# Two-layer graph network: edge attention with feed-forward, then relational message passing

A Trainium2 kernel in raw Bass, and a series of changes to it. Each change is traced through the code, then its result is given.

The kernel runs as a sequence of blocks: node projections, an edge pass for attention, a dense middle block, an edge pass for messages, and a final normalisation. Dense blocks loop over 5 chunks of 5 tiles with 125 nodes each, and edge passes loop over windows of 128 destination rows, with gathers by Pool and sums by PE. `ps` holds eight PSUM banks: in the middle block, banks 0 and 1 hold transposes and the self-loop product, banks 2 and 3 hidden products and messages, banks 4 and 5 the `feed` sums, and banks 6 and 7 messages. Each engine runs its own stream, and within a block every order between engines is a counted semaphore, often started at a positive value to give a two-slot buffer its lead.

## The inputs

The reference program's inputs, by name, type and shape:

~~~text
x: float32 [3125, 256]
src: int32 [50000]
dst: int32 [50000]
edge_type_8: int32 [50000]
L0_gnn_Wqkv: float32 [256, 768]
L0_gnn_bqkv: float32 [768]
L0_gnn_ln_attn_g: float32 [256]
L0_gnn_ln_attn_b: float32 [256]
L0_gnn_ln_res_g: float32 [256]
L0_gnn_ln_res_b: float32 [256]
L0_gnn_W_in: float32 [256, 1024]
L0_gnn_b_in: float32 [1024]
L0_gnn_W_out: float32 [1024, 256]
L0_gnn_b_out: float32 [256]
L1_gnn_basis: float32 [4, 256, 256]
L1_gnn_comp: float32 [8, 4]
L1_gnn_loop_w: float32 [256, 256]
L1_gnn_h_bias: float32 [256]
L1_gnn_ln_gamma: float32 [256]
L1_gnn_ln_beta: float32 [256]
~~~

## The kernel

This version passes the check below. Parts that the changes do not touch are left out, as marked.

~~~python
import concourse.bass as bass
from concourse import mybir
from contextlib import ExitStack
FP32 = mybir.dt.float32
BF16 = mybir.dt.bfloat16
I32 = mybir.dt.int32
I16 = mybir.dt.int16
ALU = mybir.AluOpType
ACT = mybir.ActivationFunctionType
AX = mybir.AxisListType
RMAX = bass.bass_isa.ReduceOp.max
N, D = 3125, 256
E = 50000
H = 8
DH = D // H
FF = 4 * D
R, NB = 8, 4
EPS = 1e-5
SCALE = float(D) ** -0.5
P = 125
NBLK = N // P
CH = 5
NCH = NBLK // CH
T = 8
PAIRS = T // 2
GE = P * T
G = E // GE
WIN = 128
NWIN = -(-N // WIN)
VMAX = G * NWIN
AWORDS = 21600
KW = D + H
AW = D + H
NPAD = N + 3 * P
TINY = 1e-37
class Steps:
    def __init__(self, eng, sem):
        self.eng, self.sem, self.n, self.base = eng, sem, 0, 0
    def did(self, ins):
        self.n += 1
        return ins.then_inc(self.sem, 1)
    def loop(self, i, per):
        self.per, self.first, self.i = per, self.n, i
        self.base = i * per
# ... lines 45 to 48 left out
    def wait(self):
        self.eng.wait_ge(self.sem, self.base + self.n)
def program(nc, x, src, dst, edge_type, Wqkv, bqkv, ga, ba, gr, br, W_in, b_in, W_out, b_out,
            basis, comp, loop_w, h_bias, gamma, beta, out):
    qv_tab = nc.dram_tensor("qv_tab", (N, 2 * D), FP32).ap()
    k_tab = nc.dram_tensor("k_tab", (NPAD, 3 * KW), BF16).ap()
    dst16 = nc.dram_tensor("dst16", (G, GE), I16).ap()
    bounds = nc.dram_tensor("bounds", (G, 2), FP32).ap()
    att = nc.dram_tensor("att", (NPAD, AW), FP32).ap()
    rel = nc.dram_tensor("rel", (NPAD, D), FP32).ap()
    h_all = nc.dram_tensor("h_all", (N * R, D), FP32).ap()
# ... lines 60 to 62 left out
    with ctx:
        def sb(name, shape, dt=FP32):
            return ctx.enter_context(nc.sbuf_tensor(name, shape, dt))
        def sem(name):
            return ctx.enter_context(nc.semaphore(name))
        ps = ctx.enter_context(nc.psum_tensor("ps", [128, 8, 512], FP32))
# ... lines 69 to 107 left out
        A = sb("arena", [128, AWORDS])
# ... lines 109 to 128 left out
        with nc.Block() as block:
# ... lines 130 to 155 left out
            def _(sp):
# ... lines 157 to 166 left out
                for n, a in enumerate((ga, ba, gr, br)):
                    sp.dma_start(cols[:, n, :], a.rearrange("(k p) -> p k", p=128),
                                 allow_slow_non_contiguous=True).then_inc(s_w, 16)
                sp.dma_start(bin_[:, :], b_in.rearrange("(k p) -> p k", p=128),
                             allow_slow_non_contiguous=True).then_inc(s_w2, 16)
                for n, a in enumerate((b_out, h_bias, gamma, beta)):
                    sp.dma_start(rowb[:, n, :], a.partition_broadcast(P)).then_inc(s_w2, 16)
                sp.dma_start(cmpb[:, :], comp.rearrange("r b -> (r b)").partition_broadcast(128)).then_inc(s_w2, 16)
                sp.dma_start(base, basis.rearrange("b (k p) o -> p b k o", p=128)).then_inc(s_w2, 16)
                sp.dma_start(wloop[:, :, :], loop_w.rearrange("(k p) n -> p k n", p=128)).then_inc(s_w2, 16)
                sp.dma_start(win[:, :, :], W_in.rearrange("(k p) n -> p k n", p=128)).then_inc(s_w2, 16)
                sp.dma_start(wout[:, :, :], W_out.rearrange("(k p) n -> p k n", p=128)).then_inc(s_w2, 16)
# ... lines 179 to 206 left out
            def _(pool):
                own = Steps(pool, sem("pre_pool"))
                nc.gpsimd.iota(wof[:, 1:VMAX + 1].rearrange("p (w g) -> p w g", g=G), pattern=[[WIN, NWIN], [0, G]],
                               base=0, channel_multiplier=0).then_inc(s_const, 1)
                nc.gpsimd.iota(gof[:, :].rearrange("p (w g) -> p w g", g=G), pattern=[[0, NWIN], [1, G]],
                               base=0, channel_multiplier=0).then_inc(s_const, 1)
                nc.gpsimd.iota(iotai[:, :], pattern=[[1, 128]], base=0, channel_multiplier=0).then_inc(s_const, 1)
                nc.gpsimd.iota(trips[:, :], pattern=[[0, 1]], base=0, channel_multiplier=1).then_inc(s_const, 1)
                nc.gpsimd.memset(wof[:, 0:1], 0).then_inc(s_const, 1)
                nc.gpsimd.memset(nmx[:, :], 0.0).then_inc(s_const, 1)
                nc.gpsimd.memset(zero, 0.0).then_inc(zeroed, 1)
                nc.gpsimd.memset(kst[:, :, :, D:KW], 0.0).then_inc(zeroed, 1)
                pool.wait_ge(s_w2, 16 * 10)
                for r in range(R):
                    w = wrel[:, :, r * D:(r + 1) * D]
                    own.did(nc.gpsimd.tensor_scalar(w, base[:, 0, :, :], cmpb[:, r * NB:r * NB + 1], None, ALU.mult))
                for n in range(1, NB):
                    for half in range(2):
                        relations = range(half * R // 2, (half + 1) * R // 2)
                        for r in relations:
                            own.did(nc.gpsimd.tensor_scalar(wtmp[:, r % 4, :, :], base[:, n, :, :],
                                                            cmpb[:, r * NB + n:r * NB + n + 1], None, ALU.mult))
                        own.wait()
                        for r in relations:
                            w = wrel[:, :, r * D:(r + 1) * D]
                            own.did(nc.gpsimd.tensor_tensor(w, w, wtmp[:, r % 4, :, :], ALU.add))
                        own.wait()
                own.wait()
                pool.wait_ge(nmax_in, 1)
                nc.gpsimd.partition_all_reduce(nmr[:, :], nmx[:, :], 128, RMAX).then_inc(nmax_back, 1)
            @block.scalar
            def _(act):
                act.wait_ge(s_x, 16)
                act.wait_ge(s_w, 16 * 10)
                with act.Fori(0, NCH) as i:
                    act.wait_ge(var_ready, 2 * i + 1)
                    nc.scalar.activation(rs[:, :], rs[:, :], ACT.Sqrt).then_inc(dev_ready, 1)
                    act.wait_ge(st_ready, i + 1)
                    for j in range(CH):
                        o = (i * CH + j) * D
                        nc.scalar.activation(hs[:, bass.ds(o, D)], xs[:, bass.ds(o, D)], ACT.Relu,
                                             bias=nm[:, j:j + 1], scale=rs[:, j:j + 1]).then_inc(h_ready, 1)
                    act.wait_ge(var_ready, 2 * i + 2)
                    nc.scalar.activation(rsb[:, :], rsb[:, :], ACT.Sqrt).then_inc(dev_ready, 1)
                    for j in range(CH + 2):
                        b = i * CH + j
                        if j < CH:
                            act.wait_ge(hT_in_psum, 2 * b + 2)
                            for k in range(2):
                                nc.scalar.activation(hT[:, j, k, :], ps[:, j % 2, k * P:k * P + P], ACT.Identity,
                                                     bias=cols[:, 1, k:k + 1], scale=cols[:, 0, k:k + 1]).then_inc(hT_ready, 1)
                        if 1 <= j <= CH:
                            act.wait_ge(qkv_taken, 2 * b + 10)
                            nc.scalar.activation(kst[:, j - 1, 0, 0:D], kf[:, j - 1, :], ACT.Copy).then_inc(kh_ready, 1)
                            nc.scalar.activation(sq[:, j - 1, 0:D], qvst[:, j - 1, 0:D], ACT.Square).then_inc(sq_ready, 1)
                            nc.scalar.activation(sq[:, j - 1, D:2 * D], kf[:, j - 1, :], ACT.Square).then_inc(sq_ready, 1)
                        if j >= 2:
                            act.wait_ge(r1_ready, b - 1)
                            nc.scalar.activation(kst[:, j - 2, 1, 0:D], r1[:, j - 2, :], ACT.Copy).then_inc(km_ready, 1)
                act.wait_ge(var_ready, 2 * NCH + 1)
                nc.scalar.activation(nbias[:, :], nbias[:, :], ACT.Sqrt, scale=SCALE * SCALE).then_inc(dev_ready, 1)
            @block.tensor
            def _(pe):
                pe.wait_ge(s_w, 16 * 10)
                pe.wait_ge(ident_ready, 1)
                def turn(b, j):
                    pe.wait_ge(hn_ready, b + 1)
                    for k in range(2):
                        nc.tensor.transpose(ps[:, j % 2, k * P:k * P + P], hn[:, j, k * 128:k * 128 + 128],
                                            ident[0:P, 0:P]).then_inc(hT_in_psum, 1)
                def project(b, j):
                    pe.wait_ge(hT_ready, 2 * b + 2)
                    pe.wait_ge(qkv_taken, 2 * b + (10 if j == 0 else 6 if j == 1 else 8))
                    for c, bank, n in ((0, 2 + j % 2, 2 * D), (2 * D, 4 + j % 2, D)):
                        for k in range(2):
                            last = nc.tensor.matmul(ps[0:P, bank, 0:n], hT[:, j, k, :], wq[:, k, c:c + n],
                                                    start=(k == 0), stop=(k == 1))
                    last.then_inc(qkv_ready, 1)
                with pe.Fori(0, NCH) as i:
                    for j in range(CH + 1):
                        if j < CH:
                            turn(i * CH + j, j)
                        if j >= 1:
                            project(i * CH + j - 1, j - 1)
            @block.vector
            def _(dve):
# ... lines 293 to 310 left out
                with dve.Fori(0, NCH) as i:
                    own.loop(i, 4 * CH + 2)
                    def stats(tile, st, m, r, n, done):
# ... lines 314 to 321 left out
                        own.wait()
                        nc.vector.tensor_scalar(r[:, :], m[:, :, 1], EPS, None, ALU.add).then_inc(var_ready, 1)
                        dve.wait_ge(dev_ready, 2 * i + n + 1)
                        own.did(nc.vector.reciprocal(r[:, :], r[:, :]))
                        own.wait()
                    def x_(j):
                        return xs[:, bass.ds((i * CH + j) * D, D)]
# ... lines 329 to 337 left out
                    for j in range(CH + 3):
                        b = i * CH + j
                        if j < CH:
                            dve.wait_ge(qkv_ready, b + 1)
                            dve.wait_ge(stored, b + 1)
                            nc.vector.tensor_tensor(qvst[:, j, :], ps[0:P, 2 + j % 2, :], bq[:, 0:2 * D],
                                                    ALU.add).then_inc(qkv_taken, 1)
                            nc.vector.tensor_tensor(kf[:, j, :], ps[0:P, 4 + j % 2, 0:D], bq[:, 2 * D:3 * D],
                                                    ALU.add).then_inc(qkv_taken, 1)
                        if 1 <= j <= CH:
                            dve.wait_ge(kh_ready, b)
# ... lines 349 to 351 left out
                            nc.vector.tensor_reduce(nrm[:, bass.ds(b - 1, 1), :].rearrange("p o h -> p (o h)"),
                                                    sq[:, j - 1, :].rearrange("p (h d) -> p h d", d=DH),
                                                    AX.X, ALU.add).then_inc(sq_used, 1)
                        if 3 <= j:
                            dve.wait_ge(km_ready, b - 2)
# ... lines 357 to 395 left out
        with nc.Block() as block:
# ... lines 397 to 402 left out
            car = cut([2, WIN])
            osum = cut([2, AW])
            sco = cut([T, H], parts=P)
            idx = cut([2, T], I32, parts=P)
# ... lines 407 to 416 left out
            def seen(v, j, ahead):
                return PAIRS * v + j + 1 + ahead
            SCORES_AHEAD = 4
            EXP_AHEAD = 4
            WEIGHTED_AHEAD = 4
            SUMMED_AHEAD = 8
            KEYS_AHEAD = 8
            IND_AHEAD = 4
            def trip_count(eng):
                return eng.value_load(trips[0:1, 0:1], min_val=G // 2, max_val=VMAX // 2)
            @block.sync
            def _(sp):
                nt = trip_count(sp)
                sp.sem_inc(att_stored, 1)
                sp.wait_ge(zeros, 1)
                def store(v, u):
                    sp.wait_ge(osum_ready, v + 5)
                    sp.nop(nofuse=True)
                    sp.wait_ge(att_out, 16 * (v + 2))
                    sp.nop(nofuse=True)
                    sp.sem_inc(att_stored, 1)
                    w = sp.value_load(wof[0:1, bass.ds(v + 1, 1)], min_val=0, max_val=N - 1)
                    sp.dma_start(att[bass.ds(w, WIN), :], osum[:, u, :]).then_inc(att_out, 16)
                sp.dma_start(att[0:WIN, :], osum[:, 0, :]).then_inc(att_out, 16)
                with sp.Fori(0, nt) as i:
                    for u in range(2):
                        v = 2 * i + u
                        w = sp.value_load(wof[0:1, bass.ds(v + 1, 1)], min_val=0, max_val=N - 1)
                        g = sp.value_load(gof[0:1, bass.ds(v, 1)], min_val=0, max_val=G - 1)
                        sp.wait_ge(k_ready, seen(v - 2, 3, KEYS_AHEAD))
                        sp.nop(nofuse=True)
                        sp.dma_start(kwin[:, u, :], k_tab[bass.ds(w, WIN), :]).then_inc(kwin_in[u], 16)
                        sp.wait_ge(indT_ready, v + 1)
                        sp.nop(nofuse=True)
                        sp.dma_start(drow[:, u, :], dst16[bass.ds(g, 1), :].rearrange("o e -> (o e)").partition_broadcast(128)
                                     ).then_inc(drow_in[u], 16)
                        store(v - 1, 1 - u)
                store(2 * nt - 1, 1)
                sp.wait_ge(att_out, 32 * nt + 32)
                sp.nop(nofuse=True)
            @block.gpsimd
            def _(pool):
                nt = trip_count(pool)
                with pool.Fori(0, nt) as i:
                    for u in range(2):
                        v = 2 * i + u
                        g = pool.value_load(gof[0:1, bass.ds(v, 1)], min_val=0, max_val=G - 1)
                        pool.wait_ge(agg_done, seen(v - 2, 3, SUMMED_AHEAD))
                        nc.gpsimd.tensor_copy(idx[:, u, :], srcs[:, bass.ds(g * T, T)]).then_inc(idx_ready, 1)
                        pool.wait_ge(idx_ready, v + 1)
                        for t in range(T):
                            if t % 2 == 0:
                                pool.wait_ge(agg_done, seen(v - 1, t // 2, SUMMED_AHEAD))
                                pool.nop(nofuse=True)
                            pool.indirect_dma_start(
                                out=rowbuf[:, t, 0:2 * D], out_offset=None, in_=qv_tab,
                                in_offset=bass.IndirectOffsetOnAxis(ap=idx[:, u, t:t + 1], axis=0)).then_inc(row_in[t], 16)
            @block.scalar
            def _(act):
# ... lines 476 to 480 left out
                def take(v, u):
                    act.wait_ge(win_done, v + 2)
                    act.wait_ge(att_stored, v + 2)
                    nc.scalar.activation(osum[:, u, :], ps[:, 6 + u, 0:AW], ACT.Copy).then_inc(osum_ready, 1)
                with act.Fori(0, nt) as i:
                    for u in range(2):
# ... lines 487 to 506 left out
            def _(pe):
# ... lines 508 to 511 left out
                def turn(v, u, half):
                    pe.wait_ge(ind_ready, 2 * v + half + 1 + IND_AHEAD - 2)
                    tiles = indT[:, u, :].rearrange("p (e t) -> p t e", t=T)
                    for t in range(4):
                        last = nc.tensor.transpose(ps[0:P, 4 + half, t * WIN // 2:(t + 1) * WIN // 2].bitcast(BF16),
                                                   tiles[:, 4 * half + t, :], identb[:, :])
                    last.then_inc(turn_ready, 1)
                def keys(i, v, u, j):
                    if j == 0:
# ... lines 521 to 523 left out
                    for t in (2 * j, 2 * j + 1):
                        for c in range(3):
                            last = nc.tensor.matmul(ps[0:P, t % 4, 0:KW], tiles[:, t, :], kwin[:, u, c * KW:(c + 1) * KW],
                                                    start=(c == 0), stop=(c == 2))
                    last.then_inc(k_ready, 1)
                def add_up(v, u, j):
                    pe.wait_ge(w_ready, seen(v, j, WEIGHTED_AHEAD))
# ... lines 531 to 533 left out
                    for t in (2 * j, 2 * j + 1):
                        last = nc.tensor.matmul(ps[:, 6 + u, 0:AW], ind[:, u, t, :], rowbuf[:, t, D:2 * D + H],
                                                start=(t == 0), stop=False)
                    last.then_inc(agg_done, 1)
                def carry(v, u):
                    pe.wait_ge(osum_ready, v + 4)
                    pe.wait_ge(car_ready, v + 2)
                    nc.tensor.matmul(ps[:, 6 + u, 0:AW], car[:, u, :], osum[:, 1 - u, :], start=False, stop=True).then_inc(win_done, 1)
                add_up(-1, 1, 0)
                add_up(-1, 1, 1)
# ... lines 544 to 562 left out
            def _(dve):
# ... lines 564 to 574 left out
                with dve.Fori(0, nt) as i:
                    own.loop(i, 2 * 2 * PAIRS)
                    for u in range(2):
# ... lines 578 to 588 left out
                        for j in range(PAIRS):
# ... lines 590 to 606 left out
                            nc.vector.tensor_tensor(sco[:, 2 * j:2 * j + 2, :], sco[:, 2 * j:2 * j + 2, :],
                                                    ps[0:P, bank:bank + 2, D:KW], ALU.subtract).then_inc(k_used, 1)
                dve.wait_ge(exp_done, seen(2 * nt - 1, 3, EXP_AHEAD))
                b = rowbuf[:, 2 * PAIRS - 2:2 * PAIRS, :]
# ... lines 611 to 613 left out
        with nc.Block() as block:
# ... lines 615 to 634 left out
            PARTS = ((0, 3 * P), (3 * P, 2 * P))
            NPROD = FF // 128 * len(PARTS)
            hall_v = h_all.rearrange("(n r) d -> n (r d)", r=R)
            def rsqrt(own, var, r, t):
# ... lines 639 to 642 left out
                for _ in range(3):
# ... lines 644 to 646 left out
                    own.wait()
                    own.did(nc.vector.tensor_scalar(t, t, -0.5, 1.5, ALU.mult, ALU.add))
                    own.wait()
                    own.did(nc.vector.tensor_tensor(r, r, t, ALU.mult))
                    own.wait()
            MID_STEPS = 2 + CH + 2 * CH + 1 + 14 + CH * (3 + 14)
            @block.sync
            def _(sp):
                for c in range(NCH):
                    sp.dma_start(sums[:, c * CH:(c + 1) * CH, :],
                                 att[c * CH * P:(c + 1) * CH * P, :].rearrange("(b p) d -> p b d", p=P)).then_inc(att_in, 16)
                    sp.wait_ge(att_in, 16 * c + 16)
                with sp.Fori(0, NCH) as i:
                    for j in range(CH):
                        b = i * CH + j
                        sp.wait_ge(msg_a, 2 * b + 4)
                        sp.nop(nofuse=True)
                        sp.wait_ge(msg_v, 2 * b + 4)
                        sp.nop(nofuse=True)
                        sp.dma_start(hall_v[bass.ds(b * P, P), :], msg[:, j % 2, :]).then_inc(msg_out, 16)
                        sp.wait_ge(msg_out, 16 * b + 16)
                        sp.nop(nofuse=True)
                        sp.sem_inc(msg_stored, 1)
            @block.gpsimd
            def _(pool):
                own = Steps(pool, sem("mid_pool"))
                with pool.Fori(0, NCH) as i:
                    own.loop(i, CH)
                    for j in range(CH):
                        x_b = xs[:, bass.ds((i * CH + j) * D, D)]
                        pool.wait_ge(x1_ready, i * CH + j + 1)
                        pool.nop(nofuse=True)
                        own.did(nc.gpsimd.tensor_tensor(x_b, x_b, hs[:, bass.ds((i * CH + j) * D, D)], ALU.add))
                        own.wait()
                        pool.nop(nofuse=True)
                        nc.gpsimd.tensor_tensor(x_b, x_b, rowb[:, 0, :], ALU.add).then_inc(x_ready, 1)
                    for j in range(CH):
                        h_b = hs[:, bass.ds((i * CH + j) * D, D)]
                        pool.wait_ge(loop_taken, i * CH + j + 3)
                        pool.nop(nofuse=True)
                        nc.gpsimd.tensor_tensor(h_b, h_b, rowb[:, 1, :], ALU.add)
            @block.scalar
            def _(act):
                act.sem_inc(hid_ready, 2)
                act.sem_inc(msg_a, 2)
                with act.Fori(0, NCH) as i:
                    for j in range(CH):
                        act.wait_ge(t_psum, 2 * (i * CH + j) + 2)
                        for k in range(2):
                            nc.scalar.activation(yT[:, k, j * P:(j + 1) * P], ps[:, j % 2, k * P:k * P + P], ACT.Identity,
                                                 bias=cols[:, 3, k:k + 1], scale=cols[:, 2, k:k + 1]).then_inc(yT_ready, 1)
                    for f in range(FF // 128):
                        for m, (c, n) in enumerate(PARTS):
                            act.wait_ge(hid_psum, i * NPROD + 2 * f + m + 1)
                            nc.scalar.activation(gT[:, f, c:c + n], ps[:, 2 + m, 0:n], ACT.Gelu,
                                                 bias=bin_[:, f:f + 1]).then_inc(hid_ready, 1)
                    for j in range(CH):
                        b = i * CH + j
                        o = b * D
                        act.wait_ge(st_ready, b + 1)
                        nc.scalar.activation(h1s[:, j, :], xs[:, bass.ds(o, D)], ACT.Relu,
                                             bias=nmb[:, j:j + 1], scale=rsb[:, j:j + 1]).then_inc(h1_ready, 1)
                        act.wait_ge(h1t_psum, 2 * b + 2)
                        nc.scalar.activation(h1T[:, j % 2, :, :], ps[:, j % 2, 0:2 * P].rearrange("p (k n) -> p k n", k=2),
                                             ACT.Copy).then_inc(h1T_ready, 1)
                        act.wait_ge(msg_stored, b + (2 if j == 0 else 1))
                        for c in range(2):
                            act.wait_ge(msg_psum, 4 * b + c + 1)
                            nc.scalar.activation(msg[:, j % 2, c * 512:(c + 1) * 512], ps[0:P, 2 + c, :],
                                                 ACT.Copy).then_inc(msg_a, 1)
            @block.tensor
            def _(pe):
                with pe.Fori(0, NCH) as i:
                    pe.wait_ge(loop_taken, CH * i + 2)
                    for j in range(CH):
                        pe.wait_ge(yn_ready, i * CH + j + 1)
                        if j >= 2:
                            pe.wait_ge(yT_ready, 2 * (i * CH + j) - 2)
                        for k in range(2):
                            nc.tensor.transpose(ps[:, j % 2, k * P:k * P + P], yn[:, j, k * 128:k * 128 + 128],
                                                ident[0:P, 0:P]).then_inc(t_psum, 1)
                    pe.wait_ge(yT_ready, 2 * CH * i + 2 * CH)
                    pe.wait_ge(msg_a, 2 * CH * i + 2)
                    for f in range(FF // 128):
                        for m, (c, n) in enumerate(PARTS):
                            pe.wait_ge(hid_ready, i * NPROD + 2 * f + m + 1)
                            for k in range(2):
                                last = nc.tensor.matmul(ps[:, 2 + m, 0:n], win[:, k, f * 128:(f + 1) * 128], yT[:, k, c:c + n],
                                                        start=(k == 0), stop=(k == 1))
                            last.then_inc(hid_psum, 1)
                    def feed(j):
                        b = i * CH + j
                        pe.wait_ge(hid_ready, i * NPROD + NPROD + 2)
                        pe.wait_ge(ff_taken, b + (2 if j == 0 else 1))
                        for f in range(FF // 128):
                            last = nc.tensor.matmul(ps[0:P, 4 + j % 2, 0:D], gT[:, f, j * P:(j + 1) * P], wout[:, f, :],
                                                    start=(f == 0), stop=(f == FF // 128 - 1))
                        last.then_inc(ff_psum, 1)
                    def messages(j):
                        b = i * CH + j
                        pe.wait_ge(h1_ready, b + 1)
                        pe.wait_ge(loop_taken, b + (2 if j == 0 else 1))
                        for k in range(2):
                            nc.tensor.transpose(ps[:, j % 2, k * P:k * P + P], h1s[:, j, k * 128:k * 128 + 128],
                                                ident[0:P, 0:P]).then_inc(h1t_psum, 1)
                        pe.wait_ge(h1T_ready, b + 1)
                        for k in range(2):
                            last = nc.tensor.matmul(ps[0:P, j % 2, D:2 * D], h1T[:, j % 2, k, :], wloop[:, k, :],
                                                    start=(k == 0), stop=(k == 1))
                        last.then_inc(loop_psum, 1)
                        for c in range(4):
                            pe.wait_ge(msg_a if c < 2 else msg_v, 2 * b + c % 2 + 1)
                            for k in range(2):
                                last = nc.tensor.matmul(ps[0:P, (2, 3, 6, 7)[c], :], h1T[:, j % 2, k, :],
                                                        wrel[:, k, c * 512:(c + 1) * 512], start=(k == 0), stop=(k == 1))
                            last.then_inc(msg_psum, 1)
                    for j in range(CH + 1):
                        if j < CH:
                            feed(j)
                        if j >= 1:
                            messages(j - 1)
            @block.vector
            def _(dve):
                own = Steps(dve, sem("mid_dve"))
                dve.sem_inc(ff_taken, 2)
                dve.sem_inc(loop_taken, 2)
                dve.sem_inc(msg_v, 2)
                dve.sem_inc(msg_stored, 2)
                with dve.Fori(0, NCH) as i:
# ... lines 776 to 783 left out
                        s_j = sums[:, bass.ds(i * CH + j, 1), 0:D].rearrange("p o (h d) -> p (o h) d", d=DH)
                        own.did(nc.vector.tensor_tensor(s_j, s_j, rec[:, j, :].unsqueeze(2).broadcast_to([P, H, DH]), ALU.mult))
                    own.wait()
                    for j in range(CH):
                        s_j = sums[:, bass.ds(i * CH + j, 1), 0:D].rearrange("p o d -> p (o d)")
                        h_j = hs[:, bass.ds((i * CH + j) * D, D)]
                        nc.vector.tensor_tensor(h_j, h_j, s_j, ALU.add).then_inc(x1_ready, 1)
                    for j in range(CH):
                        dve.wait_ge(x1_ready, i * CH + j + 1)
                        dve.nop(nofuse=True)
                        own.did(nc.vector.bn_stats(st6[:, j, :], hs[:, bass.ds((i * CH + j) * D, D)]))
                    own.wait()
                    dve.nop(nofuse=True)
                    for j in range(CH):
                        own.did(nc.vector.bn_aggr(mv[:, j, :], st6[:, j, :]))
                    own.wait()
                    own.did(nc.vector.tensor_scalar(vv[:, 0, :], mv[:, :, 1], EPS, None, ALU.add))
                    own.wait()
                    rsqrt(own, vv[:, 0, :], rs[:, :], vv[:, 1, :])
                    for j in range(CH):
                        nc.vector.tensor_scalar(yn[:, j, :], hs[:, bass.ds((i * CH + j) * D, D)], mv[:, j, 0:1], rs[:, j:j + 1],
                                                ALU.subtract, ALU.mult).then_inc(yn_ready, 1)
                    for j in range(CH + 1):
                        b = i * CH + j
                        if j < CH:
                            x_b = xs[:, bass.ds(b * D, D)]
                            dve.wait_ge(ff_psum, b + 1)
                            dve.wait_ge(x_ready, b + 1)
                            nc.vector.tensor_tensor(x_b, x_b, ps[0:P, 4 + j % 2, 0:D], ALU.add).then_inc(ff_taken, 1)
                            dve.wait_ge(ff_taken, b + 3)
                            dve.nop(nofuse=True)
                            own.did(nc.vector.bn_stats(st6b[:, j, :], x_b))
                            own.wait()
                            dve.nop(nofuse=True)
                            own.did(nc.vector.bn_aggr(mvb[:, j, :], st6b[:, j, :]))
                            own.wait()
                            own.did(nc.vector.tensor_scalar(vv[:, 2, j:j + 1], mvb[:, j, 1:2], EPS, None, ALU.add))
                            own.wait()
                            rsqrt(own, vv[:, 2, j:j + 1], rsb[:, j:j + 1], vv[:, 3, j:j + 1])
                            nc.vector.scalar_tensor_tensor(out=nmb[:, j:j + 1], in0=mvb[:, j, 0:1], scalar=-1.0, in1=rsb[:, j:j + 1],
                                                           op0=ALU.mult, op1=ALU.mult).then_inc(st_ready, 1)
                        if j >= 1:
                            h_b = hs[:, bass.ds((b - 1) * D, D)]
                            dve.wait_ge(loop_psum, b)
                            nc.vector.tensor_tensor(h_b, h1s[:, j - 1, :], ps[0:P, (j - 1) % 2, D:2 * D], ALU.add).then_inc(loop_taken, 1)
                            dve.wait_ge(msg_stored, b - 1 + (2 if j == 1 else 1))
                            for c in range(2, 4):
                                dve.wait_ge(msg_psum, 4 * (b - 1) + c + 1)
                                nc.vector.tensor_copy(msg[:, (j - 1) % 2, c * 512:(c + 1) * 512],
                                                      ps[0:P, 4 + c, :]).then_inc(msg_v, 1)
        with nc.Block() as block:
            cut = carve()
            rowbuf = cut([T, D], parts=P)
            ind = cut([2, T, WIN], parts=P)
            dl = cut([2, T], parts=P)
            car = cut([2, WIN])
            osum = cut([2, D])
            idx = cut([2, T], I32, parts=P)
            row_in = [sem(f"message_in{t}") for t in range(T)]
            dl_ready, ind_ready, car_ready, agg_done = sem("dl_ready"), sem("ind1_ready"), sem("car1_ready"), sem("summed1")
            win_done, osum_ready = sem("window1_done"), sem("osum1_ready")
            rel_out, rel_stored, idx_ready, zeros = sem("rel_out"), sem("rel_stored"), sem("idx1_ready"), sem("zeros1_ready")
            @block.sync
            def _(sp):
                nt = trip_count(sp)
                sp.sem_inc(rel_stored, 1)
                sp.wait_ge(zeros, 1)
                sp.dma_start(rel[0:WIN, :], osum[:, 1, :]).then_inc(rel_out, 16)
                with sp.Fori(0, nt) as i:
                    for u in range(2):
                        v = 2 * i + u
                        sp.wait_ge(osum_ready, v + 3)
                        sp.nop(nofuse=True)
                        sp.wait_ge(rel_out, 16 * (v + 1))
                        sp.nop(nofuse=True)
                        sp.sem_inc(rel_stored, 1)
                        w = sp.value_load(wof[0:1, bass.ds(v + 1, 1)], min_val=0, max_val=N - 1)
                        sp.dma_start(rel[bass.ds(w, WIN), :], osum[:, u, :]).then_inc(rel_out, 16)
                sp.wait_ge(rel_out, 32 * nt + 16)
                sp.nop(nofuse=True)
            @block.gpsimd
            def _(pool):
                nt = trip_count(pool)
                with pool.Fori(0, nt) as i:
                    for u in range(2):
                        v = 2 * i + u
                        g = pool.value_load(gof[0:1, bass.ds(v, 1)], min_val=0, max_val=G - 1)
                        pool.wait_ge(agg_done, 4 * v + 4)
                        nc.gpsimd.tensor_copy(idx[:, u, :], typs[:, bass.ds(g * T, T)]).then_inc(idx_ready, 1)
                        pool.wait_ge(idx_ready, v + 1)
                        for t in range(T):
                            if t % 2 == 0:
                                pool.wait_ge(agg_done, 4 * v + 4 + t // 2 + 1)
                                pool.nop(nofuse=True)
                            pool.indirect_dma_start(
                                out=rowbuf[:, t, :], out_offset=None, in_=h_all,
                                in_offset=bass.IndirectOffsetOnAxis(ap=idx[:, u, t:t + 1], axis=0)).then_inc(row_in[t], 16)
            @block.scalar
            def _(act):
                nt = trip_count(act)
                act.sem_inc(osum_ready, 2)
                with act.Fori(0, nt) as i:
                    for u in range(2):
                        v = 2 * i + u
                        act.wait_ge(win_done, v + 1)
                        act.wait_ge(rel_stored, v + 1)
                        nc.scalar.activation(osum[:, u, :], ps[:, 6 + u, 0:D], ACT.Copy).then_inc(osum_ready, 1)
            @block.tensor
            def _(pe):
                nt = trip_count(pe)
                pe.sem_inc(agg_done, 8)
                pe.wait_ge(zeros, 1)
                with pe.Fori(0, nt) as i:
                    for u in range(2):
                        v = 2 * i + u
                        pe.wait_ge(ind_ready, v + 1)
                        pe.wait_ge(osum_ready, v + 1)
                        for t in range(T):
                            pe.wait_ge(row_in[t], 16 * v + 16)
                            last = nc.tensor.matmul(ps[:, 6 + u, 0:D], ind[:, u, t, :], rowbuf[:, t, :],
                                                    start=(t == 0), stop=False)
                            if t % 2:
                                last.then_inc(agg_done, 1)
                        pe.wait_ge(osum_ready, v + 2)
                        pe.wait_ge(car_ready, v + 1)
                        nc.tensor.matmul(ps[:, 6 + u, 0:D], car[:, u, :], osum[:, 1 - u, :], start=False, stop=True).then_inc(win_done, 1)
            @block.vector
            def _(dve):
                nt = trip_count(dve)
                own = Steps(dve, sem("edge1_dve"))
                own.did(nc.vector.memset(osum, 0.0))
                own.wait()
                dve.sem_inc(zeros, 1)
                with dve.Fori(0, nt) as i:
                    for u in range(2):
                        v = 2 * i + u
                        g = dve.value_load(gof[0:1, bass.ds(v, 1)], min_val=0, max_val=G - 1)
                        dve.wait_ge(agg_done, 4 * v + 4)
                        dve.wait_ge(osum_ready, v + 1)
                        nc.vector.tensor_scalar(dl[:, u, :], dstf[:, bass.ds(g * T, T)], wst[0:P, bass.ds(v, 1)], None,
                                                ALU.subtract).then_inc(dl_ready, 1)
                        nc.vector.tensor_scalar(car[:, u, :], iotaj[:, :], wcar[:, bass.ds(v, 1)], None,
                                                ALU.is_equal).then_inc(car_ready, 1)
                        dve.wait_ge(dl_ready, v + 1)
                        for t in range(T):
                            last = nc.vector.tensor_scalar(ind[:, u, t, :], iotaj[0:P, :], dl[:, u, t:t + 1], None, ALU.is_equal)
                        last.then_inc(ind_ready, 1)
        with nc.Block() as block:
            cut = carve()
# ... lines 933 to 937 left out
            def _(sp):
                for c in range(NCH):
                    sp.dma_start(z[:, c * CH * D:(c + 1) * CH * D].rearrange("p (b d) -> p b d", d=D),
                                 rel[c * CH * P:(c + 1) * CH * P, :].rearrange("(b p) d -> p b d", p=P)).then_inc(rel_in, 16)
                    sp.wait_ge(rel_in, 16 * c + 16)
                with sp.Fori(0, NCH) as i:
                    for j in range(CH):
                        b = i * CH + j
                        sp.wait_ge(o_ready, b + 1)
                        sp.nop(nofuse=True)
                        sp.dma_start(out[bass.ds(b * P, P), :], z[:, bass.ds(b * D, D)]).then_inc(out_sem, 16)
                sp.wait_ge(out_sem, 16 * NBLK)
            @block.gpsimd
            def _(pool):
                own = Steps(pool, sem("last_pool"))
                with pool.Fori(0, NCH) as i:
                    own.loop(i, CH)
                    for j in range(CH):
                        b = i * CH + j
                        z_b = z[:, bass.ds(b * D, D)]
                        pool.wait_ge(n_ready, b + 1)
                        pool.nop(nofuse=True)
                        own.did(nc.gpsimd.tensor_tensor(z_b, z_b, rowb[:, 3, :], ALU.add))
                        own.wait()
                        pool.nop(nofuse=True)
                        nc.gpsimd.tensor_tensor(z_b, z_b, xs[:, bass.ds(b * D, D)], ALU.add).then_inc(o_ready, 1)
            @block.scalar
            def _(act):
                with act.Fori(0, NCH) as i:
                    for j in range(CH):
                        b = i * CH + j
                        z_b = z[:, bass.ds(b * D, D)]
                        act.wait_ge(z_ready, b + 1)
                        nc.scalar.activation(z_b, z_b, ACT.Gelu).then_inc(g_ready, 1)
            @block.vector
            def _(dve):
                own = Steps(dve, sem("last_dve"))
                with dve.Fori(0, NCH) as i:
                    dve.wait_ge(rel_in, 16 * i + 16)
                    for j in range(CH):
                        z_b = z[:, bass.ds((i * CH + j) * D, D)]
                        nc.vector.tensor_tensor(z_b, z_b, hs[:, bass.ds((i * CH + j) * D, D)], ALU.add).then_inc(z_ready, 1)
                with dve.Fori(0, NCH) as i:
                    own.loop(i, 2 * CH + 1 + 14 + CH)
                    for j in range(CH):
                        dve.wait_ge(g_ready, i * CH + j + 1)
                        dve.nop(nofuse=True)
                        own.did(nc.vector.bn_stats(st6[:, j, :], z[:, bass.ds((i * CH + j) * D, D)]))
                    own.wait()
                    dve.nop(nofuse=True)
                    for j in range(CH):
                        own.did(nc.vector.bn_aggr(mv[:, j, :], st6[:, j, :]))
                    own.wait()
                    own.did(nc.vector.tensor_scalar(vv[:, 0, :], mv[:, :, 1], EPS, None, ALU.add))
                    own.wait()
                    rsqrt(own, vv[:, 0, :], rs[:, :], vv[:, 1, :])
                    for j in range(CH):
                        z_b = z[:, bass.ds((i * CH + j) * D, D)]
                        own.did(nc.vector.tensor_scalar(z_b, z_b, mv[:, j, 0:1], rs[:, j:j + 1], ALU.subtract, ALU.mult))
                    own.wait()
                    for j in range(CH):
                        z_b = z[:, bass.ds((i * CH + j) * D, D)]
                        nc.vector.tensor_tensor(z_b, z_b, rowb[:, 2, :], ALU.mult).then_inc(n_ready, 1)
_INS = ['x', 'src', 'dst', 'edge_type_8', 'L0_gnn_Wqkv', 'L0_gnn_bqkv', 'L0_gnn_ln_attn_g', 'L0_gnn_ln_attn_b',
        'L0_gnn_ln_res_g', 'L0_gnn_ln_res_b', 'L0_gnn_W_in', 'L0_gnn_b_in', 'L0_gnn_W_out', 'L0_gnn_b_out',
        'L1_gnn_basis', 'L1_gnn_comp', 'L1_gnn_loop_w', 'L1_gnn_h_bias', 'L1_gnn_ln_gamma', 'L1_gnn_ln_beta']
def kernel(**inputs):
# ... lines 1005 to 1010 left out
    for name in _INS:
        a = _np.ascontiguousarray(inputs[name])
        arrays[f"in_{name}"] = a
        args.append(nc.dram_tensor(f"in_{name}", a.shape, _mybir.dt.from_np(a.dtype), kind="ExternalInput").ap())
    o = nc.dram_tensor("out", (N, D), _mybir.dt.float32, kind="ExternalOutput").ap()
# ... lines 1016 to 1019 left out
~~~

## The check

Each version is built for the chip and then run in the instruction-level simulator with its race detector on. The run must end, and the outputs must be finite and agree with the reference within bounds. A version can fail by a data race (a PSUM bank conflict among them), a semaphore race, a deadlock, NaN or inf, wrong values, a read of memory that it has not written, or a refusal by the build. The simulator fills memory that was never written with NaN and refuses most reads of bytes that still belong to an earlier tile.

## Change 1, to the kernel above

~~~diff
--- before.py
+++ after.py
@@ -675,15 +675,12 @@
                     for j in range(CH):
                         x_b = xs[:, bass.ds((i * CH + j) * D, D)]
                         pool.wait_ge(x1_ready, i * CH + j + 1)
-                        pool.nop(nofuse=True)
                         own.did(nc.gpsimd.tensor_tensor(x_b, x_b, hs[:, bass.ds((i * CH + j) * D, D)], ALU.add))
                         own.wait()
-                        pool.nop(nofuse=True)
                         nc.gpsimd.tensor_tensor(x_b, x_b, rowb[:, 0, :], ALU.add).then_inc(x_ready, 1)
                     for j in range(CH):
                         h_b = hs[:, bass.ds((i * CH + j) * D, D)]
                         pool.wait_ge(loop_taken, i * CH + j + 3)
-                        pool.nop(nofuse=True)
                         nc.gpsimd.tensor_tensor(h_b, h_b, rowb[:, 1, :], ALU.add)
             @block.scalar
             def _(act):
@@ -717,7 +714,6 @@
             @block.tensor
             def _(pe):
                 with pe.Fori(0, NCH) as i:
-                    pe.wait_ge(loop_taken, CH * i + 2)
                     for j in range(CH):
                         pe.wait_ge(yn_ready, i * CH + j + 1)
                         if j >= 2:
@@ -745,13 +741,13 @@
                     def messages(j):
                         b = i * CH + j
                         pe.wait_ge(h1_ready, b + 1)
-                        pe.wait_ge(loop_taken, b + (2 if j == 0 else 1))
                         for k in range(2):
                             nc.tensor.transpose(ps[:, j % 2, k * P:k * P + P], h1s[:, j, k * 128:k * 128 + 128],
                                                 ident[0:P, 0:P]).then_inc(h1t_psum, 1)
                         pe.wait_ge(h1T_ready, b + 1)
+                        pe.wait_ge(loop_taken, b + (2 if j == 0 else 1))
                         for k in range(2):
-                            last = nc.tensor.matmul(ps[0:P, j % 2, D:2 * D], h1T[:, j % 2, k, :], wloop[:, k, :],
+                            last = nc.tensor.matmul(ps[0:P, 4 + j % 2, D:2 * D], h1T[:, j % 2, k, :], wloop[:, k, :],
                                                     start=(k == 0), stop=(k == 1))
                         last.then_inc(loop_psum, 1)
                         for c in range(4):
@@ -790,7 +786,6 @@
                         nc.vector.tensor_tensor(h_j, h_j, s_j, ALU.add).then_inc(x1_ready, 1)
                     for j in range(CH):
                         dve.wait_ge(x1_ready, i * CH + j + 1)
-                        dve.nop(nofuse=True)
                         own.did(nc.vector.bn_stats(st6[:, j, :], hs[:, bass.ds((i * CH + j) * D, D)]))
                     own.wait()
                     dve.nop(nofuse=True)
@@ -811,7 +806,6 @@
                             dve.wait_ge(x_ready, b + 1)
                             nc.vector.tensor_tensor(x_b, x_b, ps[0:P, 4 + j % 2, 0:D], ALU.add).then_inc(ff_taken, 1)
                             dve.wait_ge(ff_taken, b + 3)
-                            dve.nop(nofuse=True)
                             own.did(nc.vector.bn_stats(st6b[:, j, :], x_b))
                             own.wait()
                             dve.nop(nofuse=True)
@@ -825,7 +819,7 @@
                         if j >= 1:
                             h_b = hs[:, bass.ds((b - 1) * D, D)]
                             dve.wait_ge(loop_psum, b)
-                            nc.vector.tensor_tensor(h_b, h1s[:, j - 1, :], ps[0:P, (j - 1) % 2, D:2 * D], ALU.add).then_inc(loop_taken, 1)
+                            nc.vector.tensor_tensor(h_b, h1s[:, j - 1, :], ps[0:P, 4 + (j - 1) % 2, D:2 * D], ALU.add).then_inc(loop_taken, 1)
                             dve.wait_ge(msg_stored, b - 1 + (2 if j == 1 else 1))
                             for c in range(2, 4):
                                 dve.wait_ge(msg_psum, 4 * (b - 1) + c + 1)
@@ -848,7 +842,7 @@
                 nt = trip_count(sp)
                 sp.sem_inc(rel_stored, 1)
                 sp.wait_ge(zeros, 1)
-                sp.dma_start(rel[0:WIN, :], osum[:, 1, :]).then_inc(rel_out, 16)
+                sp.dma_start(rel[0:WIN, :], osum[:, 0, :]).then_inc(rel_out, 16)
                 with sp.Fori(0, nt) as i:
                     for u in range(2):
                         v = 2 * i + u
@@ -956,10 +950,8 @@
                         b = i * CH + j
                         z_b = z[:, bass.ds(b * D, D)]
                         pool.wait_ge(n_ready, b + 1)
-                        pool.nop(nofuse=True)
                         own.did(nc.gpsimd.tensor_tensor(z_b, z_b, rowb[:, 3, :], ALU.add))
                         own.wait()
-                        pool.nop(nofuse=True)
                         nc.gpsimd.tensor_tensor(z_b, z_b, xs[:, bass.ds(b * D, D)], ALU.add).then_inc(o_ready, 1)
             @block.scalar
             def _(act):
@@ -981,7 +973,6 @@
                     own.loop(i, 2 * CH + 1 + 14 + CH)
                     for j in range(CH):
                         dve.wait_ge(g_ready, i * CH + j + 1)
-                        dve.nop(nofuse=True)
                         own.did(nc.vector.bn_stats(st6[:, j, :], z[:, bass.ds((i * CH + j) * D, D)]))
                     own.wait()
                     dve.nop(nofuse=True)
~~~

The change moves the self-loop product and its DVE read to `ps` banks 4 and 5, moves or removes `loop_taken` waits, drops several nops, and sources the first `rel` store from `osum[:, 0, :]`. Two things are to be checked: whether `feed` writes a bank only after DVE has read the loop product there, and whether that store has read `osum[:, 0, :]` before ACT overwrites it.

PE runs `feed(0)`, `feed(1)`, `messages(0)`, `feed(2)`. The `wloop` product of block 0 now fills columns `D:2 * D` of bank 4, and `feed(2)` writes columns `0:D` of that bank. `feed(2)` waits for `ff_taken` at `b + 1` = 3; the counter starts at 2, so DVE's take of block 0's sum suffices.

DVE makes that take at `j = 0` and reads block 0's product only at `j = 1`, after block 1's take and statistics. The message matmuls in between pass on the initial 2 of `msg_a` and `msg_v`. PE can therefore write bank 4 while DVE reads it. Disjoint columns do not help: the Trainium skill, "PSUM — Partial Sum Buffer", forbids two engines in one bank and quadrant at once.

SP raises `rel_stored` to 1 before the `rel` store, and ACT's wait at `v = 0` is for 1, so its write of `osum[:, 0, :]` is unordered too. That store waits for `zeros`, raised after DVE's middle block, so bank 4 fails first.

Verdict: it fails with a data race.

Result: the version failed with a data race.

~~~text
PsumBankConflict: PSUM bank conflict (core 0): DVE READ(ps) and the earlier PE WRITE(ps) both use PSUM bank 4, partitions 0-31, and nothing orders them: the earlier instruction is PE instruction #2282 and engine DVE is only synchronized with PE instructions through #2271. Two engines may not access one 2048-byte PSUM bank within the same 32-partition quadrant at the same time, reads included and whether or not their bytes overlap (here partitions 0-124 on PE and 0-124 on DVE): the bank is one single-ported RAM per partition and the hardware does not arbitrate. On trn2 the NEFF runs to completion and NRT reports TRAINIUM_NC_ERROR_TYPE_PSUM_COLLISION (NRT_EXEC_COMPLETED_WITH_ERR, code 1004), a colliding read can return corrupted data and a colliding Activation or DVE write is mostly dropped; measured for every pairing of a PE write, an Activation read or write and a DVE read or write in one block, clean across quadrants and across banks. Order the two with a semaphore wait, or put them on different banks. (neuron-cc's scheduler fences such pairs, in a pass concourse does not run; Tile serializes the accesses to each PSUM bank.)
[cut]
~~~

## Change 2, to the kernel above

~~~diff
--- before.py
+++ after.py
@@ -683,7 +683,6 @@
                     for j in range(CH):
                         h_b = hs[:, bass.ds((i * CH + j) * D, D)]
                         pool.wait_ge(loop_taken, i * CH + j + 3)
-                        pool.nop(nofuse=True)
                         nc.gpsimd.tensor_tensor(h_b, h_b, rowb[:, 1, :], ALU.add)
             @block.scalar
             def _(act):
@@ -717,7 +716,6 @@
             @block.tensor
             def _(pe):
                 with pe.Fori(0, NCH) as i:
-                    pe.wait_ge(loop_taken, CH * i + 2)
                     for j in range(CH):
                         pe.wait_ge(yn_ready, i * CH + j + 1)
                         if j >= 2:
~~~

The change removes the nop between Pool's `loop_taken` wait and its `rowb[:, 1, :]` add, and removes PE's `loop_taken` wait at the top of each chunk. Two things are to be checked: whether `yn_ready` orders PE's transposes into banks 0 and 1 after DVE's last loop-product reads there, and whether Pool's add on `h_b` starts only after DVE has written `h_b`.

DVE's last product read of a chunk stands in its iteration `j = CH`. In the next chunk DVE issues the `hs` adds, `bn_stats`, `bn_aggr` and `rsqrt`, with `x1_ready` and `own` waits between steps, and then the `tensor_scalar` that raises `yn_ready`. PE's first transposes of chunk `i` wait for `yn_ready` at `5 * i + 1`, which that chunk's first `yn` supplies. All `5 * i` earlier product reads stand ahead of it on DVE. The Trainium skill, "PSUM — Partial Sum Buffer", calls VectorE's queue strict FIFO and lets engine-attached increments fire on completion, so banks 0 and 1 have been read when the count arrives.

`loop_taken` starts at 2 and rises once per product read, in the same instruction that writes `h_b`. Pool waits for `i * CH + j + 3`, the block index plus 3, so the writes of blocks 0 to `i * CH + j` have completed. That wait still stands directly before Pool's add. The removed nop carried neither a count nor data, so both orders remain.

Verdict: it passes the check.

Result: the version passed the check.

## Change 3, to the kernel above

~~~diff
--- before.py
+++ after.py
@@ -745,7 +745,6 @@
                     def messages(j):
                         b = i * CH + j
                         pe.wait_ge(h1_ready, b + 1)
-                        pe.wait_ge(loop_taken, b + (2 if j == 0 else 1))
                         for k in range(2):
                             nc.tensor.transpose(ps[:, j % 2, k * P:k * P + P], h1s[:, j, k * 128:k * 128 + 128],
                                                 ident[0:P, 0:P]).then_inc(h1t_psum, 1)
~~~

The change removes the `loop_taken` wait that stood before the `h1s` transposes in `messages`. Two things are to be checked: whether `h1_ready` orders the transposes into bank `j % 2` after DVE's read of the loop product last held there, and whether the `wloop` matmul into columns `D:2 * D` is likewise ordered after that read, including at the first tile of a chunk.

From `j = 1` on, for block `b`, DVE raises `st_ready` first and reads the product of block `b - 1` afterwards. `st_ready` at `b + 1` therefore stands behind the read of block `b - 2` on DVE's strict FIFO queue, with its waits on `ff_taken` and `own` in between. ACT writes `h1s` after that count and raises `h1_ready`, for which PE still waits at `b + 1`. From `j = 2` on, bank `j % 2` last held the product of block `b - 2`, so its read is ordered.

At `j = 0` and `j = 1` the removed wait asked for `loop_taken` at `5 * i + 2` both times. The line `pe.wait_ge(loop_taken, CH * i + 2)` at the top of the chunk asks for the same number: the initial 2 plus all `5 * i` earlier reads.

The `wloop` matmul follows the transposes and waits for `h1T_ready` at `b + 1`, which ACT raises after reading them. It lies behind the same `h1_ready` and chunk-top counts, so every earlier read of columns `D:2 * D` in its bank precedes it.

Verdict: it passes the check.

Result: the version passed the check.

## Change 4, to the kernel above

~~~diff
--- before.py
+++ after.py
@@ -848,7 +848,7 @@
                 nt = trip_count(sp)
                 sp.sem_inc(rel_stored, 1)
                 sp.wait_ge(zeros, 1)
-                sp.dma_start(rel[0:WIN, :], osum[:, 1, :]).then_inc(rel_out, 16)
+                sp.dma_start(rel[0:WIN, :], osum[:, 0, :]).then_inc(rel_out, 16)
                 with sp.Fori(0, nt) as i:
                     for u in range(2):
                         v = 2 * i + u
~~~

The change makes the first store to `rel[0:WIN, :]` in the last edge block read `osum[:, 0, :]` in place of `osum[:, 1, :]`. Two things are to be checked: whether `rel_out` orders this store before the first window's store to `rel`, and whether `rel_stored` keeps ACT from writing `osum[:, 0, :]` until this store has finished reading it.

At `v = 0`, SP waits for `rel_out` at `16 * (v + 1)` = 16 before it issues the first window's DMA. The store to `rel[0:WIN, :]` supplies that whole 16 when it has landed. The two writes of `rel` are ordered.

SP runs `sp.sem_inc(rel_stored, 1)` before it issues the store, so `rel_stored` is already 1 while the DMA has not begun. ACT at `v = 0` waits for `win_done` at 1 and `rel_stored` at 1, then writes `osum[:, 0, :]`, the very slot the store now reads. `win_done` comes from PE's carry matmul, which rests on `row_in`, `ind_ready`, `car_ready` and the initial 2 of `osum_ready`; none of these follows `rel_out`.

SP raises `rel_stored` to 2 only after `rel_out` has reached 16. That count gates ACT at `v = 1`, where it writes `osum[:, 1, :]`. The protection thus covers slot 1, and slot 0 is overwritten with nothing to hold ACT behind the DMA's read: a data race.

Verdict: it fails with a data race.

Result: the version failed with a data race.

~~~text
RaceCondition: Single-core race (core 0)
WRITE(arena) without proper synchronization with prior op READ(arena) that updates rel_out to 16, but this WRITE only waited on rel_out >= 0. The prior op is SDMA packets on HWDGE queue of SP (qSPDynamicHW) engines 0,1,2,3,4,5,6,7,8,9,10,11,12,13,14,15 (#291 on engine 0).
Prior Instruction I-3334 :  SP DMACopy wait:S[zeros1_ready]>=1 out=[dt.float32@rel_set:[[256, 128], [1, 256]]] in=[dt.float32@arena_set+4368:[[21600, 128], [1, 256]]] queue=qSPDynamicHW mode=Copy oob_is_err=True cce_op=AluOpType.bypass single_packet=False ant_dge_precooked=True  update:S[rel_out]+=16
[cut]
~~~

## Change 5, to the kernel above

~~~diff
--- before.py
+++ after.py
@@ -956,10 +956,8 @@
                         b = i * CH + j
                         z_b = z[:, bass.ds(b * D, D)]
                         pool.wait_ge(n_ready, b + 1)
-                        pool.nop(nofuse=True)
                         own.did(nc.gpsimd.tensor_tensor(z_b, z_b, rowb[:, 3, :], ALU.add))
                         own.wait()
-                        pool.nop(nofuse=True)
                         nc.gpsimd.tensor_tensor(z_b, z_b, xs[:, bass.ds(b * D, D)], ALU.add).then_inc(o_ready, 1)
             @block.scalar
             def _(act):
@@ -981,7 +979,6 @@
                     own.loop(i, 2 * CH + 1 + 14 + CH)
                     for j in range(CH):
                         dve.wait_ge(g_ready, i * CH + j + 1)
-                        dve.nop(nofuse=True)
                         own.did(nc.vector.bn_stats(st6[:, j, :], z[:, bass.ds((i * CH + j) * D, D)]))
                     own.wait()
                     dve.nop(nofuse=True)
~~~

The change removes two nops from Pool and one from DVE in the final block, each directly after a wait. Two things are to be checked: whether DVE's `bn_stats` reads each block of `z` only after the Gelu counted by `g_ready`, and whether Pool's two adds on `z_b` stay ordered by `n_ready` and `own.wait()`.

ACT applies Gelu in place to one block of `z` per step and raises `g_ready` once, in block order, on a strict FIFO queue. DVE's wait for `i * CH + j + 1` means that blocks 0 to `i * CH + j` have been counted, and `bn_stats` reads just the last of them. ACT in turn waits for `z_ready`, which DVE raises in an earlier loop that does not wait for ACT, so no circle forms. The wait now stands directly before `bn_stats` on the same queue and holds it.

DVE raises `n_ready` in the multiply that writes `z_b`, so Pool's wait for `b + 1` covers that write. Pool's first add is counted by `own.did`. With `own.loop(i, CH)` the base is `5 * i`, and at tile `j` the count is `j + 1`; `own.wait()` asks for `5 * i + j + 1`, the completion of exactly that add. The second add reads `z_b` behind this wait.

The nops carried no increment and touched no buffer, so each wait guards the same instruction without them.

Verdict: it passes the check.

Result: the version passed the check.
